# A change to a kernel

A Trainium2 kernel in raw Bass. Each change is traced through the code before it is run; then its result is given, and at the end why.

## The inputs

From the reference program:

~~~python
kernel_name = 'mk_seq_postln_d1_jaxref_r4_5794e5'
~~~

The reference program's inputs, by name, type and shape:

~~~text
L0_attn_x: float32 [16, 512, 256]
L0_attn_w_in: float32 [768, 256]
L0_attn_w_out: float32 [256, 256]
L0_ffn_wf: float32 [256, 256]
L0_ffn_uf: float32 [256, 256]
L0_ffn_bf: float32 [256]
L0_ffn_wi: float32 [256, 256]
L0_ffn_ui: float32 [256, 256]
L0_ffn_bi: float32 [256]
L0_ffn_wc: float32 [256, 256]
L0_ffn_uc: float32 [256, 256]
L0_ffn_bc: float32 [256]
L0_ffn_wo: float32 [256, 256]
L0_ffn_uo: float32 [256, 256]
L0_ffn_bo: float32 [256]
L0_ffn_in_c: float32 [256]
~~~

## The kernel

This version passes the check below. Parts that the changes do not touch are left out, as marked.

~~~python
import numpy as np
import concourse.bass as bass
from concourse import mybir
from contextlib import ExitStack
B, S, E = 16, 512, 256
H = 16
D = E // H
WIN = 128
NB = S // WIN
KC = E // 128
QUADS = H // 4
EPS = 1e-5
MASKED = -1e30
ROWS_Q = ((0, 0, 2), (2 * D, 0, 1))
ROWS_K = ((0, 0, 1), (D, 0, 2))
ROW_TILE = 3 * D
N_TILES = 8
ROW_BIAS = ROW_TILE + N_TILES
ROW_MAX = ROW_BIAS + 2
K_MAXIMA = ROW_MAX
K_SCORES = ROW_MAX + 1
PITCH = D + 1
VCOLS = H * PITCH + 16
STACK_DMAS = 8
PEELED = 6
MAXROW_DMAS = 2
def build(nc, x, xt, w_in, w_out, w_gates, u_gates, b_gates, w_o, u_o, b_o, in_c, pos_bias, tile_rows, out):
    F32, F32R, BF16 = mybir.dt.float32, mybir.dt.float32r, mybir.dt.bfloat16
    ACT, ALU, AX = mybir.ActivationFunctionType, mybir.AluOpType, mybir.AxisListType
    ctx = ExitStack()
    with ctx:
        def sb(name, shape, dt=F32):
            return ctx.enter_context(nc.sbuf_tensor(name, shape, dt))
        def sem(name):
            return ctx.enter_context(nc.semaphore(name))
# ... lines 36 to 41 left out
        Qs = sb("Qs", [128, H // 2, S], F32R)
        Ks = sb("Ks", [128, H // 2, S], F32R)
        qk_parts = sb("qk_parts", [128, 2, 2, 2, S], F32R)
        Vp = sb("Vp", [128, NB, VCOLS])
        Pt = sb("Pt", [128, 4, 2 * S])
        xt_raw = sb("xt_raw", [128, KC, S])
        xT = sb("xT", [128, 2, KC, S], F32R)
        max_q = sb("max_q", [128, 16])
# ... lines 50 to 70 left out
        bo_sb = sb("bo_sb", [128, E])
        minus_half = sb("minus_half", [128, NB])
        ident = sb("ident", [128, 128])
        ident_bf = sb("ident_bf", [128, 128], BF16)
        ident_r = sb("ident_r", [128, 128], F32R)
        mask = sb("mask", [128, 2, 2, 32], BF16)
        pos_raw = sb("pos_raw", [H, S])
        pos_parts = sb("pos_parts", [H, 2, S], F32R)
        tiles_raw = sb("tiles_raw", [N_TILES, 2, S])
        tiles_r = sb("tiles_r", [N_TILES, 2, S], F32R)
        banks = [ctx.enter_context(nc.psum_tensor(f"bank{i}", [128, S], F32)) for i in range(8)]
        MX, SC, CTX = banks[0:2], banks[2:4], banks[4]
        X, Y, Z = banks[5:8]
# ... lines 84 to 89 left out
        x1_dram = nc.dram_tensor("x1_dram", [B, S, E], F32).ap()
        parts_dram = nc.dram_tensor("parts_dram", [2, 2, H // 2, 2, D, S], F32).ap()
        tok = "(n p) e -> p n e"
        win_in, weights_in, small_in, pos_in = sem("win_in"), sem("weights_in"), sem("small_in"), sem("pos_in")
# ... lines 94 to 97 left out
        posrow = sem("posrow")
        out_sem = [sem(f"out{i}") for i in range(4)]
        const_ready, const_step, mem_ready, v_ones, w_hi, w_lo, c_init = (
            sem(n) for n in ("const_ready", "const_step", "mem_ready", "v_ones", "w_hi", "w_lo", "c_init"))
        pos_split, pos_hi, c0_hi, c0_lo = sem("pos_split"), sem("pos_hi"), sem("c0_hi"), sem("c0_lo")
        waits_passed = sem("waits_passed")
        bias_ready = sem("bias_ready")
        mx_ready, sc_ready, mt_ready, pv_ready, ct_ready, v_ready, qk_ready, ot_ready, op_ready, xt_ready, f_ready = (
            sem(n) for n in ("mx_ready", "sc_ready", "mt_ready", "pv_ready", "ct_ready", "v_ready", "qk_ready",
                             "ot_ready", "op_ready", "xt_ready", "f_ready"))
        exp_done, ctx_done, maxrow_done, v_done, qkhi_done, othi_done, x1hi_done, gate_done, chi_done, xhi_done = (
            sem(n) for n in ("exp_done", "ctx_done", "maxrow_done", "v_done", "qkhi_done", "othi_done", "x1hi_done",
                             "gate_done", "chi_done", "xhi_done"))
        red_done, rden_done, o_done, qklo_done, otlo_done, y_done, stat_done, mv_done, x1_done = (
            sem(n) for n in ("red_done", "rden_done", "o_done", "qklo_done", "otlo_done", "y_done",
                             "stat_done", "mv_done", "x1_done"))
# ... lines 114 to 121 left out
        STAGED = ((Win, w_stage[:, 0:1536]), (Wout, w_stage[:, 1536:2048]), (Wg, w_stage[:, 2048:3584]),
                  (Wo, w_stage[:, 3584:4096]), (Ug, gate[:, :, :].rearrange("p a b -> p (a b)")), (Uo, ctx_raw[:, :]))
        own_wait = (nc.gpsimd.engine, nc.sync.engine)
        def real(t):
            return not isinstance(t, int) or 0 <= t < B
        def wait(eng, s, per, t, k):
            if isinstance(t, int):
                if t < 0:
                    return
                k, t = (per, B - 1) if t >= B else (k, t)
                if per * t + k <= 0:
                    return
            eng.wait_ge(s, per * t + k)
            if not isinstance(t, int) and eng.engine in own_wait:
                stand_alone(eng)
        def stand_alone(eng):
            eng.sem_inc(waits_passed, 1)
        def before(t, g):
            return (t, g - 1) if g else (t - 1, QUADS - 1)
        def freed(eng, t, *users):
            for s, per, dt, k in (users if isinstance(t, int) else users[:1]):
                wait(eng, s, per, t + dt, k)
        LAST_GATES = (*MX, *SC, CTX)
        def gate_bank(t, k, bank):
            return LAST_GATES[k] if isinstance(t, int) and t == B - 1 and k < len(LAST_GATES) else bank
        def head(g, hh):
            h = 4 * g + hh
            return 64 * (h % 2), h // 2
        def steps(eng, step, last=B):
            for t in range(PEELED):
                step(t, t // 4, t % 4)
            rounds = (last - PEELED) // 4
            with eng.Fori(0, rounds) as r:
                for i in range(PEELED, PEELED + 4):
                    step(4 * r + i, r + i // 4, i % 4)
            for t in range(4 * rounds + PEELED, B):
                step(t, t // 4, t % 4)
        @block.sync
        def _(sp):
            v = "(c p) n -> p c n"
            sp.dma_start(xt_raw[:, :, :], xt[0].rearrange("(c p) s -> p c s", p=128)).then_inc(xt_in, 16)
            sp.dma_start(w_stage[:, 0:1536].rearrange("p (c n) -> p c n", c=KC), w_in.rearrange(v, p=128)).then_inc(win_in, 16)
            sp.dma_start(pos_raw[:, :], pos_bias).then_inc(pos_in, 16)
            sp.dma_start(tiles_raw[:, :, :], tile_rows).then_inc(pos_in, 16)
            sp.dma_start(bias_raw[:, :, :], b_gates).then_inc(small_in, 16)
            sp.dma_start(inc_sb[:, :], in_c).then_inc(small_in, 16)
            sp.dma_start(bo_sb[:, :], b_o).then_inc(small_in, 16)
            sp.dma_start(w_stage[:, 1536:2048].rearrange("p (c n) -> p c n", c=KC), w_out.rearrange(v, p=128)).then_inc(weights_in, 16)
            sp.dma_start(w_stage[:, 2048:3584].rearrange("p (c n) -> p c n", c=KC), w_gates.rearrange(v, p=128)).then_inc(weights_in, 16)
            sp.dma_start(w_stage[:, 3584:4096].rearrange("p (c n) -> p c n", c=KC), w_o.rearrange(v, p=128)).then_inc(weights_in, 16)
            sp.dma_start(gate[:, :, :].rearrange("p a b -> p (a b)").rearrange("p (c n) -> p c n", c=KC),
                         u_gates.rearrange(v, p=128)).then_inc(weights_in, 16)
            sp.dma_start(ctx_raw[:, :].rearrange("p (c n) -> p c n", c=KC), u_o.rearrange(v, p=128)).then_inc(weights_in, 16)
            def constant_rows():
                sp.wait_ge(pos_split, 2)
                for par in range(2):
                    r = 64 * par + ROW_TILE
                    for which, dst in enumerate((Qs, Ks)):
                        sp.dma_start(dst[r:r + N_TILES, :, :].bitcast(F32),
                                     tiles_r[:, which, :].bitcast(F32).unsqueeze(1).to_broadcast([N_TILES, H // 2, S])).then_inc(posrow, 16)
                    for part in range(2):
                        r = 64 * par + ROW_BIAS + part
                        sp.dma_start(Ks[r:r + 1, :, :].bitcast(F32),
                                     pos_parts[H // 2 * par:H // 2 * (par + 1), part, :].bitcast(F32)).then_inc(posrow, 16)
            def parts_to_dram(t, c):
                wait(sp, stacked[c], 16 * STACK_DMAS, t - 1, 16 * STACK_DMAS)
                for which in range(2):
                    wait(sp, qklo_done, 4, t, 2 * c + which + 1)
                    for part in range(2):
                        sp.dma_start(parts_dram[c, which, :, part, :, :],
                                     qk_parts[:, c, which, part, :].bitcast(F32)).then_inc(parts_out[c][which], 16)
            def stack(t, c):
                wait(sp, sc_ready, 32, t - 1, 16 * c + 16)
                for which in range(2):
                    wait(sp, parts_out[c][which], 32, t, 32)
                for which, (dst, groups) in enumerate(((Qs, ROWS_Q), (Ks, ROWS_K))):
                    src = parts_dram[c, which].rearrange("(b o) l d s -> o (l d) b s", o=2)
                    for odd in range(2):
                        for r, part, n in groups:
                            sp.dma_start(dst[64 * odd + r:64 * odd + r + n * D, 4 * c:4 * c + 4, :].bitcast(F32),
                                         src[odd, part * D:(part + n) * D, :, :]).then_inc(stacked[c], 16)
            def max_to_stack(t, g):
                wait(sp, maxrow_done, 4, t, g + 1)
                for odd in range(2):
                    r = 64 * odd + ROW_MAX
                    sp.dma_start(Qs[r:r + 1, 2 * g:2 * g + 2, :].bitcast(F32),
                                 max_rows[8 * odd:8 * odd + 8, :].bitcast(F32)).then_inc(maxrow[g], 16)
            def iteration(t):
                if real(t + 1):
                    wait(sp, xlo_done, 2, t, 2)
                    sp.dma_start(xt_raw[:, :, :], xt[t + 1].rearrange("(c p) s -> p c s", p=128)).then_inc(xt_in, 16)
                if real(t - 1):
                    wait(sp, y_done, 2, t - 2, 2)
                    sp.dma_start(x_res[:, :, :], x[t - 1].rearrange(tok, p=128)).then_inc(xres_in, 16)
                if real(t):
                    max_to_stack(t, 0)
                    parts_to_dram(t, 1)
                    stack(t, 1)
                    max_to_stack(t, 1)
                if real(t - 1):
                    wait(sp, x1_done, 4, t - 1, 4)
                    sp.dma_start(x1_dram[t - 1].rearrange(tok, p=128), y[:, :, :]).then_inc(x1_out, 16)
                if real(t):
                    if real(t + 1):
                        parts_to_dram(t + 1, 0)
                    max_to_stack(t, 2)
                    if real(t + 1):
                        stack(t + 1, 0)
                    max_to_stack(t, 3)
# ... lines 231 to 243 left out
            def load(t, i):
                sp.dma_start(ring[i], x1_dram[t].rearrange(tok, p=128)).then_inc(x1_in[i], 16)
# ... lines 246 to 259 left out
        def _(pool):
            gp = nc.gpsimd
            gp.memset(Qs[:, :, :].bitcast(F32), 1.0).then_inc(mem_ready, 1)
            gp.memset(ident[:, :], 0.0).then_inc(const_step, 1)
            gp.memset(mask[:, :, :, :], 0.0).then_inc(const_step, 1)
            gp.memset(minus_half[:, :], -0.5).then_inc(const_step, 1)
            pool.wait_ge(const_step, 3)
            gp.affine_select(out=ident[:, :], in_=ident[:, :], compare_op=ALU.not_equal, fill=1.0, base=0,
                             pattern=[[-1, 128]], channel_multiplier=1).then_inc(const_step, 1)
            gp.memset(mask[:, 0, 0, :], MASKED).then_inc(const_step, 1)
            for m in range(4):
                own, prev = mask[32 * m:32 * m + 32, :, 1, :], mask[32 * m:32 * m + 32, 1, 0, :]
                pool.wait_ge(const_step, 5 + 2 * m)
                gp.affine_select(out=own, in_=own, compare_op=ALU.is_ge, fill=MASKED, base=0,
                                 pattern=[[0, 2], [-1, 32]], channel_multiplier=1).then_inc(const_step, 1)
                pool.wait_ge(const_step, 6 + 2 * m)
                gp.affine_select(out=prev, in_=prev, compare_op=ALU.is_ge, fill=MASKED, base=0,
                                 pattern=[[1, 32]], channel_multiplier=-1).then_inc(const_step, 1)
            pool.wait_ge(const_step, 13)
            gp.tensor_copy(ident_bf[:, :], ident[:, :]).then_inc(const_ready, 1)
            gp.tensor_copy(ident_r[:, :], ident[:, :]).then_inc(const_ready, 1)
            gp.memset(Vp[:, :, :], 1.0).then_inc(v_ones, 1)
            def window(t, g, hh):
                p4 = Pt[:, hh, :].rearrange("p (j c) -> p j c", c=256)
                wait(pool, exp_done, 32, t, 8 * g + 2 * hh + 2)
                gp.affine_select(out=p4[:, :, 0:128], in_=p4[:, :, 0:128], compare_op=ALU.is_ge, fill=0.0, base=0,
                                 pattern=[[0, 4], [1, 128]], channel_multiplier=-1)
                gp.affine_select(out=p4[:, 0:3, 128:256], in_=p4[:, 0:3, 128:256], compare_op=ALU.is_ge, fill=0.0, base=0,
                                 pattern=[[0, 3], [-1, 128]], channel_multiplier=1).then_inc(masked_done, 1)
            def inverse_std(t):
                wait(pool, mv_done, 4, t, 4)
                gp.tensor_scalar(var_eps[:, :], mean_var[:, 0, :, 1], EPS, None, ALU.add).then_inc(vareps_done, 1)
                wait(pool, vareps_done, 1, t, 1)
                wait(pool, x1_done, 4, t - 1, 4)
                gp.tensor_tensor(rstd[:, 0, :], var_eps[:, :], minus_half[:, :], ALU.pow).then_inc(rstd_done, 1)
            def iteration(t):
                for g in range(QUADS):
                    pt, pg = before(t, g)
                    if real(pt):
                        for hh in range(4):
                            window(pt, pg, hh)
                    if g == 1 and real(t - 1):
                        inverse_std(t - 1)
# ... lines 303 to 327 left out
        def _(act):
            sc = nc.scalar
            def weights_hi(n):
                dst, src = STAGED[n]
                sc.activation(dst[:, 0, :, :].rearrange("p a b -> p (a b)"), src, ACT.Copy).then_inc(w_hi, 1)
            def x_hi(t, c):
                if c == 0:
                    wait(act, xt_in, 16, t, 16)
                    wait(act, v_ready, 2, t - 1, 2)
                sc.activation(xT[:, 0, c, :], xt_raw[:, c, :], ACT.Copy).then_inc(xhi_done, 1)
            def qk_hi(t, k, bank):
                wait(act, parts_out[k // 2][k % 2], 32, t - 1, 32)
                wait(act, qk_ready, 4, t, k + 1)
                sc.activation(qk_parts[:, k // 2, k % 2, 0, :], bank[:, :], ACT.Copy,
                              scale=float(D) ** -0.5 if k % 2 == 0 else 1.0).then_inc(qkhi_done, 1)
            def v_out(t, half, bank):
                if half == 0:
                    wait(act, pv_ready, 4, t - 1, 4)
                wait(act, v_ready, 2, t, half + 1)
                sc.activation(Vp[:, 2 * half:2 * half + 2, 0:H * PITCH].rearrange("p n (h d) -> p n h d", d=PITCH)[:, :, :, 0:D],
                              bank[:, :].rearrange("p (n h d) -> p n h d", n=2, h=H), ACT.Copy).then_inc(v_done, 1)
            def exps(t, g, hh):
                if hh == 0:
                    wait(act, pv_ready, 4, t, g)
                for a, n in enumerate((S, S - WIN)):
                    wait(act, sc_ready, 32, t, 8 * g + 2 * hh + a + 1)
                    sc.activation(Pt[:, hh, S * a:S * a + n], SC[a][:, 0:n], ACT.Exp).then_inc(exp_done, 1)
            def max_row(t, g):
                pt, pg = before(t, g)
                wait(act, maxrow[pg], 16 * MAXROW_DMAS, pt, 16 * MAXROW_DMAS)
                wait(act, mt_ready, 4, t, g + 1)
                sc.activation(max_rows[:, :], CTX[0:16, 0:128], ACT.Copy, scale=-1.0).then_inc(maxrow_done, 1)
            def ctx_out(t, g):
                wait(act, pv_ready, 4, t, g + 1)
                wait(act, ct_ready, 4, t, g)
                sc.activation(ctx_raw[:, :], CTX[:, :], ACT.Copy).then_inc(ctx_done, 1)
            def ot_hi(t, c, bank):
                if c == 0:
                    wait(act, op_ready, 2, t - 1, 2)
                wait(act, ot_ready, 2, t, c + 1)
                sc.activation(oT[:, 0, c, :], bank[:, :], ACT.Copy).then_inc(othi_done, 1)
            def x1_hi(t, c, bank):
                if c == 0:
                    wait(act, f_ready, 6, t - 1, 6)
                wait(act, xt_ready, 2, t, c + 1)
                sc.activation(x1T[:, 0, c, :], bank[:, :], ACT.Copy).then_inc(x1hi_done, 1)
# ... lines 374 to 383 left out
            def c_hi(t):
                wait(act, f_ready, 6, t, 6)
                for j in range(KC):
                    wait(act, c_done, 2, t, j + 1)
                    sc.activation(cT[:, 0, j, :], c2[:, j, :], ACT.Copy, scale=0.5).then_inc(chi_done, 1)
            def iteration(t):
                p1, p2, n1, now = real(t - 1), real(t - 2), real(t + 1), real(t)
                if p1: exps(t - 1, 3, 0)
                if p2: gates(t - 2, 4, Y)
                if p1: exps(t - 1, 3, 1)
                if p2: gates(t - 2, 5, Z)
                if p1: exps(t - 1, 3, 2)
                if now: qk_hi(t, 2, X)
                if p1: exps(t - 1, 3, 3)
                if now: max_row(t, 0)
                if now: qk_hi(t, 3, Y)
                if p1: ctx_out(t - 1, 3)
                if p2: c_hi(t - 2)
                if now: exps(t, 0, 0)
                if now: v_out(t, 0, X)
                if now: exps(t, 0, 1)
                if p1:
                    ot_hi(t - 1, 0, Z)
                    ot_hi(t - 1, 1, X)
                if now: exps(t, 0, 2)
                if now: v_out(t, 1, Y)
                if n1: x_hi(t + 1, 0)
                if now: exps(t, 0, 3)
                if n1: x_hi(t + 1, 1)
                if now: max_row(t, 1)
                if now: ctx_out(t, 0)
                if now: exps(t, 1, 0)
                if now: exps(t, 1, 1)
                if n1: qk_hi(t + 1, 0, Z)
                if now: exps(t, 1, 2)
                if p1:
                    x1_hi(t - 1, 0, Y)
                    x1_hi(t - 1, 1, Z)
                if now: exps(t, 1, 3)
                if n1: qk_hi(t + 1, 1, X)
                if now: max_row(t, 2)
                if p1: gates(t - 1, 0, Y)
                if now: ctx_out(t, 1)
                if now: exps(t, 2, 0)
                if now: exps(t, 2, 1)
                if p1: gates(t - 1, 1, X)
                if now: exps(t, 2, 2)
                if p1: gates(t - 1, 2, Y)
                if now: exps(t, 2, 3)
                if now: max_row(t, 3)
                if now: ctx_out(t, 2)
                if p1: gates(t - 1, 3, X)
# ... lines 436 to 450 left out
                x_hi(0, c)
            act.wait_ge(win_in, 16)
            weights_hi(0)
            act.wait_ge(pos_in, 32)
            sc.activation(tiles_r[:, :, :], tiles_raw[:, :, :], ACT.Copy).then_inc(pos_split, 1)
            sc.activation(pos_parts[:, 0, :], pos_raw[:, :], ACT.Copy).then_inc(pos_hi, 1)
            qk_hi(0, 0, Z)
            qk_hi(0, 1, X)
# ... lines 459 to 463 left out
            for j in range(KC):
                sc.activation(cT[:, 0, j, :], c2[:, j, :], ACT.Copy, scale=0.5).then_inc(c0_hi, 1)
            act.wait_ge(v_ones, 1)
            act.wait_ge(w_lo, 6)
# ... lines 468 to 474 left out
            def hi2(t, i):
                if not isinstance(t, int) or t >= 2:
                    act.wait_ge(o2_ready, 2 * t - 2)
                for c in range(KC):
                    act.wait_ge(t2_ready, 2 * t + (c + 1))
                    sc.activation(parts2[i][:, 0, c, :], banks[2 * i + c][:, :], ACT.Copy).then_inc(t2hi, 1)
# ... lines 481 to 490 left out
            def layernorm2(t, i):
                act.wait_ge(sh2, t + 1)
                z = z_ring[i % 4]
                for n in range(NB):
                    sc.activation(z[:, n, :], z[:, n, :], ACT.Identity, bias=shift[:, i % 2, n:n + 1],
                                  scale=rstd[:, i % 2, n:n + 1]).then_inc(fin2, 1)
# ... lines 497 to 504 left out
        def _(dve):
            ve = nc.vector
            def minus_hi(out_, in_, hi, scale=1.0):
                return ve.scalar_tensor_tensor(out_, in_, scale, hi.bitcast(F32), op0=ALU.mult, op1=ALU.subtract)
            def weights_lo(n):
                dst, src = STAGED[n]
                dve.wait_ge(w_hi, n + 1)
                minus_hi(dst[:, 1, :, :].rearrange("p a b -> p (a b)"), src,
                         dst[:, 0, :, :].rearrange("p a b -> p (a b)")).then_inc(w_lo, 1)
            def x_lo(t, c):
                wait(dve, xhi_done, 2, t, c + 1)
                minus_hi(xT[:, 1, c, :], xt_raw[:, c, :], xT[:, 0, c, :]).then_inc(xlo_done, 1)
            def qk_lo(t, k, bank):
                wait(dve, qkhi_done, 4, t, k + 1)
                minus_hi(qk_parts[:, k // 2, k % 2, 1, :], bank[:, :], qk_parts[:, k // 2, k % 2, 0, :],
                         float(D) ** -0.5 if k % 2 == 0 else 1.0).then_inc(qklo_done, 1)
            def maxima(t, g, hh):
                if hh == 0:
                    wait(dve, mt_ready, 4, t, g)
                for a in range(2):
                    wait(dve, mx_ready, 32, t, 8 * g + 2 * hh + a + 1)
                    at = 8 * (hh % 2) + 4 * (hh // 2) + 2 * a
                    ve.tensor_reduce(out=max_q[:, at:at + 2],
                                     in_=MX[a][:, :].rearrange("p (n k) -> p n k", n=2), axis=AX.X, op=ALU.max).then_inc(red_done, 1)
            def normalise(t, g, bank):
                c4 = bank[:, :].rearrange("p (n h d) -> p n h d", n=NB, h=4)
                wait(dve, ct_ready, 4, t, g + 1)
                wait(dve, o_done, 4, t, g)
                ve.reciprocal(rden[:, :].rearrange("p (n h) -> p n h", n=NB), c4[:, :, :, D]).then_inc(rden_done, 1)
                wait(dve, rden_done, 4, t, g + 1)
                wait(dve, ot_ready, 2, t - 1, 2)
                o4 = o_tok[:, :, 4 * D * g:4 * D * (g + 1)].rearrange("p n (h d) -> p n h d", h=4)
                r4 = rden[:, :].rearrange("p (n h) -> p n h", n=NB).unsqueeze(3).to_broadcast([128, NB, 4, D])
                ve.tensor_tensor(o4, c4[:, :, :, 0:D], r4, ALU.mult).then_inc(o_done, 1)
            def ot_lo(t, c, bank):
                wait(dve, othi_done, 2, t, c + 1)
                minus_hi(oT[:, 1, c, :], bank[:, :], oT[:, 0, c, :]).then_inc(otlo_done, 1)
# ... lines 542 to 557 left out
            def layernorm(t):
                wait(dve, rstd_done, 1, t, 1)
                for n in range(NB):
                    ve.tensor_scalar(y[:, n, :], y[:, n, :], mean_var[:, 0, n, 0:1], rstd[:, 0, n:n + 1],
                                     ALU.subtract, ALU.mult).then_inc(x1_done, 1)
            def x1_lo(t, c, bank):
                wait(dve, x1hi_done, 2, t, c + 1)
                minus_hi(x1T[:, 1, c, :], bank[:, :], x1T[:, 0, c, :]).then_inc(x1lo_done, 1)
# ... lines 566 to 574 left out
            def c_lo(t):
                for j in range(KC):
                    wait(dve, chi_done, 2, t, j + 1)
                    minus_hi(cT[:, 1, j, :], c2[:, j, :], cT[:, 0, j, :], 0.5).then_inc(clo_done, 1)
            def iteration(t):
                p1, p2, n1, now = real(t - 1), real(t - 2), real(t + 1), real(t)
                if now:
                    for hh in range(4):
                        maxima(t, 0, hh)
                if p1: normalise(t - 1, 2, Z)
                if now: qk_lo(t, 2, X)
                if p2: update(t - 2, 1)
                if now: qk_lo(t, 3, Y)
                if now: maxima(t, 1, 0)
                if p1: normalise(t - 1, 3, Z)
                if p2: c_lo(t - 2)
                if now: maxima(t, 1, 1)
                if p1:
                    ot_lo(t - 1, 0, Z)
                    ot_lo(t - 1, 1, X)
                if now: maxima(t, 1, 2)
                if now: maxima(t, 1, 3)
                if n1: x_lo(t + 1, 0)
                if p1: residual(t - 1, 0, Z)
                if n1: x_lo(t + 1, 1)
                if p1: residual(t - 1, 1, X)
                if p1: statistics(t - 1)
                if now: maxima(t, 2, 0)
                if now: normalise(t, 0, Y)
                if now: maxima(t, 2, 1)
                if p1: layernorm(t - 1)
                if n1: qk_lo(t + 1, 0, Z)
                if now: maxima(t, 2, 2)
                if p1:
                    x1_lo(t - 1, 0, Y)
                    x1_lo(t - 1, 1, Z)
                if now: maxima(t, 2, 3)
                if n1: qk_lo(t + 1, 1, X)
                if now:
                    for hh in range(4):
                        maxima(t, 3, hh)
                    normalise(t, 1, Z)
                if p1: update(t - 1, 0)
# ... lines 618 to 659 left out
            def lo2(t, i):
                for c in range(KC):
                    dve.wait_ge(t2hi, 2 * t + (c + 1))
                    minus_hi(parts2[i][:, 1, c, :], banks[2 * i + c][:, :], parts2[i][:, 0, c, :]).then_inc(t2lo, 1)
            def finish(t, rnd, i):
# ... lines 665 to 676 left out
                for n in range(NB):
                    dve.wait_ge(st2, 4 * t + (n + 1))
                    stand_alone(dve)
                    ve.bn_aggr(mean_var[:, i % 2, n, :], stats[:, n, :]).then_inc(mv2, 1)
            lo2(0, 0)
            lo2(1, 1)
            for a in range(2):
                dve.wait_ge(cu_ready, a + 1)
                ve.tensor_tensor(x_hidden[:, a, :].rearrange("p (n e) -> p n e", n=2), banks[6 + a][:, :].rearrange("p (n e) -> p n e", n=2),
                                 bo_sb[:, :].unsqueeze(1).to_broadcast([128, 2, E]), ALU.add).then_inc(cu_sum, 1)
            for a in range(2):
                dve.wait_ge(cuhi_done, a + 1)
# ... lines 689 to 691 left out
        @block.tensor
        def _(pe):
            te = nc.tensor
            TOGETHER = ((0, 0), (0, 1), (0, 2), (1, 0), (1, 1), (2, 2), (3, 2))
            PASSES = ((0, 0), (0, 1), (1, 0))
            def product(out_, pairs, s, first=True, last=True):
                todo = [(w(a), m(b)) for w, m in pairs for a, b in PASSES]
                for n, (w, m) in enumerate(todo):
                    ins = te.matmul(out_, w, m, start=(first and n == 0), stop=(last and n == len(todo) - 1))
                if s is not None:
                    ins.then_inc(s, 1)
            def masked_scores(t, g, hh):
                base, blk = head(g, hh)
                if hh == 0:
                    wait(pe, stacked[g // 2], 16 * STACK_DMAS, t, 16 * STACK_DMAS)
                q, k = Qs[base:base + K_MAXIMA, blk, :], Ks[base:base + K_MAXIMA, blk, :]
                for halves in ((0, 1),) if (g, hh) in TOGETHER else ((0,), (1,)):
                    for a in halves:
                        wait(pe, red_done, 32, t, 8 * g + 2 * hh + a - 1)
                        for n in (2 * a, 2 * a + 1):
                            keys = k[:, (n - 1) * WIN:(n + 1) * WIN] if n else k[:, 0:WIN].unsqueeze(1).to_broadcast([K_MAXIMA, 2, WIN])
                            te.matmul(MX[a][:, 256 * (n % 2):256 * (n % 2) + 256], q[:, n * WIN:(n + 1) * WIN], keys,
                                      start=(n % 2 == 0), stop=False, skip_group_check=True)
                    for a in halves:
                        for m in range(4):
                            cut = MX[a][32 * m:32 * m + 32, :].rearrange("p (n c) -> p n c", n=4)[:, :, 32 * m:32 * m + 32]
                            edge = mask[:, :, :, :].rearrange("p n b c -> p (n b) c") if a == 0 else \
                                mask[:, 1, :, :].unsqueeze(1).to_broadcast([128, 2, 2, 32])
                            ins = te.matmul(cut, ident_bf[:, 32 * m:32 * m + 32], edge, start=False, stop=True, skip_group_check=True)
                        ins.then_inc(mx_ready, 1)
            def max_transpose(t, g):
                wait(pe, red_done, 32, t, 8 * g + 8)
                wait(pe, ctx_done, 4, t, g - 1)
                te.transpose(CTX[0:16, 0:128], max_q[:, :], ident[:, :]).then_inc(mt_ready, 1)
            def scores(t, g, hh):
                base, blk = head(g, hh)
                if hh == 0:
                    wait(pe, maxrow[g], 16 * MAXROW_DMAS, t, 16 * MAXROW_DMAS)
                q, k = Qs[base:base + K_SCORES, blk, :], Ks[base:base + K_SCORES, blk, :]
                for a in range(2):
                    wait(pe, exp_done, 32, t, 8 * g + 2 * hh + a - 1)
                    for j in (2 * a, 2 * a + 1):
                        width = min(2 * WIN, S - j * WIN)
                        ins = te.matmul(SC[a][:, 256 * (j % 2):256 * (j % 2) + width], k[:, j * WIN:(j + 1) * WIN],
                                        q[:, j * WIN:j * WIN + width], start=True, stop=True)
                    ins.then_inc(sc_ready, 1)
            def values(t, g, slot_t):
                wait(pe, masked_done, 16, t, 4 * g + 4)
                if g == 0:
                    wait(pe, v_done, 2, t, 2)
                nt, ng = (t, g + 1) if g < 3 else (slot_t, 0)
                if real(nt):
                    wait(pe, maxrow_done, 4, nt, ng + 1)
                else:
                    wait(pe, ctx_done, 4, t, g)
                for j in range(NB):
                    width = min(2 * WIN, S - j * WIN)
                    for hh in range(4):
                        h = 4 * g + hh
                        ins = te.matmul(CTX[32 * hh:32 * hh + 32, j * WIN:j * WIN + width], Vp[:, j, PITCH * h:PITCH * h + 32],
                                        Pt[:, hh, 256 * j:256 * j + width], start=(j == 0), stop=(j == NB - 1),
                                        skip_group_check=True)
                ins.then_inc(pv_ready, 1)
            def ctx_transpose(t, g, bank):
                wait(pe, ctx_done, 4, t, g + 1)
                for n in range(NB):
                    ins = te.transpose(bank[:, WIN * n:WIN * (n + 1)], ctx_raw[:, WIN * n:WIN * (n + 1)], ident[:, :])
                ins.then_inc(ct_ready, 1)
            def project_qk(t, k, bank):
                wait(pe, xlo_done, 2, t, 2)
                col = E * (k % 2) + 128 * (k // 2)
                product(bank[:, :], [(lambda a, c=c: Win[:, a, c, col:col + 128], lambda b, c=c: xT[:, b, c, :])
                                     for c in range(KC)], qk_ready)
            def project_v(t, half, bank):
                for n in (2 * half, 2 * half + 1):
                    product(bank[:, E * (n % 2):E * (n % 2) + E],
                            [(lambda a, c=c: xT[:, a, c, n * WIN:(n + 1) * WIN], lambda b, c=c: Win[:, b, c, 2 * E:3 * E])
                             for c in range(KC)], v_ready if n % 2 else None)
            def o_transpose(t, c, bank):
                wait(pe, o_done, 4, t, 4)
                for n in range(NB):
                    ins = te.transpose(bank[:, WIN * n:WIN * (n + 1)], o_tok[:, n, 128 * c:128 * c + 128], ident[:, :])
                ins.then_inc(ot_ready, 1)
            def project_out(t, half, bank):
                wait(pe, otlo_done, 2, t, 2)
                for n in (2 * half, 2 * half + 1):
                    product(bank[:, E * (n % 2):E * (n % 2) + E],
                            [(lambda a, c=c: oT[:, a, c, n * WIN:(n + 1) * WIN], lambda b, c=c: Wout[:, b, c, :])
                             for c in range(KC)], op_ready if n % 2 else None)
            def x1_transpose(t, c, bank):
                wait(pe, x1_done, 4, t, 4)
                for n in range(NB):
                    ins = te.transpose(bank[:, WIN * n:WIN * (n + 1)], y[:, n, 128 * c:128 * c + 128], ident[:, :])
                ins.then_inc(xt_ready, 1)
            def gate_pairs(k, weight, operand):
                col = E * (k % 3) + 128 * (k // 3)
                return [(lambda a, c=c: weight[:, a, c, col:col + 128], lambda b, c=c: operand[:, b, c, :]) for c in range(KC)]
            def last_gates_of_state(gates_of):
                pe.wait_ge(clo_done, 2 * (B - 1))
                pe.wait_ge(red_done, 32 * B)
                pe.wait_ge(exp_done, 32 * B)
                pe.wait_ge(ctx_done, 4 * B)
                for k in gates_of:
                    product(LAST_GATES[k][:, :], gate_pairs(k, Ug, cT), None, last=False)
            def gate_product(t, k, bank):
                if k == 0:
                    wait(pe, x1lo_done, 2, t, 2)
                    wait(pe, clo_done, 2, t - 1, 2)
                if gate_bank(t, k, bank) is bank:
                    product(bank[:, :], gate_pairs(k, Ug, cT) + gate_pairs(k, Wg, x1T), f_ready)
                else:
                    product(gate_bank(t, k, bank)[:, :], gate_pairs(k, Wg, x1T), f_ready, first=False)
            def iteration(t):
                p1, p2, n1, now = real(t - 1), real(t - 2), real(t + 1), real(t)
                def attend(g, hh):
                    pt, pg = before(t, g)
                    if now:
                        masked_scores(t, g, hh)
                    if real(pt):
                        scores(pt, pg, hh)
                attend(0, 0)
                if p2:
                    freed(pe, t, (gate_done, 6, -2, 3), (gate_done, 6, -2, 1), (x1lo_done, 2, -2, 1))
# ... lines 815 to 931 left out
                last_gates_of_state((3, 4))
                for k in range(4):
                    gate_product(t, k, None)
            pe.wait_ge(const_ready, 2)
            pe.wait_ge(w_lo, 1)
            project_qk(0, 0, Z)
            project_qk(0, 1, X)
            pe.wait_ge(posrow, 16 * 8)
            iteration(0)
            pe.wait_ge(w_lo, 6)
            pe.wait_ge(c0_lo, 2)
# ... lines 943 to 988 left out
def kernel(L0_attn_x, L0_attn_w_in, L0_attn_w_out, L0_ffn_wf, L0_ffn_uf, L0_ffn_bf, L0_ffn_wi, L0_ffn_ui, L0_ffn_bi,
           L0_ffn_wc, L0_ffn_uc, L0_ffn_bc, L0_ffn_wo, L0_ffn_uo, L0_ffn_bo, L0_ffn_in_c):
    import concourse.bacc as bacc
    from concourse.bass_utils import run_bass_kernel_spmd
    def rows(a):
        return np.ascontiguousarray(a)
    slopes = np.exp2(-(np.arange(H, dtype=np.float32) + 1.0) * 8.0 / H).astype(np.float32)
    positions = np.arange(S, dtype=np.float32) - S // 2
    tile = np.arange(S) // 32
    behind = (tile[None, :] - np.arange(N_TILES)[:, None]) % N_TILES
    left_out = np.where(behind > 4, np.float32(MASKED), np.float32(0))
    in_tile = (tile[None, :] % N_TILES == np.arange(N_TILES)[:, None]).astype(np.float32)
    tile_rows = np.ascontiguousarray(np.stack([left_out, in_tile], axis=1).astype(np.float32))
    arrays = {
        "x": rows(L0_attn_x),
        "xt": rows(np.transpose(L0_attn_x, (0, 2, 1))),
# ... lines 1005 to 1011 left out
        "b_o": rows(np.broadcast_to(np.reshape(L0_ffn_bo, (1, E)), (128, E))),
        "in_c": rows(np.transpose(np.reshape(L0_ffn_in_c, (KC, 128)))),
        "pos_bias": -np.concatenate([slopes[0::2], slopes[1::2]])[:, None] * positions[None, :],
        "tile_rows": tile_rows,
    }
    nc = bacc.Bacc("TRN2", target_bir_lowering=False, num_devices=1)
    args = [nc.dram_tensor(f"in_{n}", a.shape, mybir.dt.from_np(a.dtype), kind="ExternalInput").ap() for n, a in arrays.items()]
    result = nc.dram_tensor("result", (B, S, E), mybir.dt.float32, kind="ExternalOutput").ap()
# ... lines 1020 to 1023 left out
~~~

## The check

Each version is built for the chip and then run in the instruction-level simulator with its race detector on. The run must end, and the outputs must be finite and agree with the reference within bounds. A version can fail by a data race, a semaphore race, a deadlock, NaN or inf, wrong values, a read of memory that it has not written, or a refusal by the build. The simulator fills memory that was never written with NaN and refuses most reads of bytes that still belong to an earlier tile.

## Change 1, to the kernel above

~~~diff
--- before.py
+++ after.py
@@ -24,6 +24,7 @@
 STACK_DMAS = 8
 PEELED = 6
 MAXROW_DMAS = 2
+POSROW_DMAS = 8
 def build(nc, x, xt, w_in, w_out, w_gates, u_gates, b_gates, w_o, u_o, b_o, in_c, pos_bias, tile_rows, out):
     F32, F32R, BF16 = mybir.dt.float32, mybir.dt.float32r, mybir.dt.bfloat16
     ACT, ALU, AX = mybir.ActivationFunctionType, mybir.AluOpType, mybir.AxisListType
@@ -71,9 +72,8 @@
         bo_sb = sb("bo_sb", [128, E])
         minus_half = sb("minus_half", [128, NB])
         ident = sb("ident", [128, 128])
-        ident_bf = sb("ident_bf", [128, 128], BF16)
         ident_r = sb("ident_r", [128, 128], F32R)
-        mask = sb("mask", [128, 2, 2, 32], BF16)
+        mask = sb("mask", [128, 2 * WIN])
         pos_raw = sb("pos_raw", [H, S])
         pos_parts = sb("pos_parts", [H, 2, S], F32R)
         tiles_raw = sb("tiles_raw", [N_TILES, 2, S])
@@ -144,9 +144,8 @@
         LAST_GATES = (*MX, *SC, CTX)
         def gate_bank(t, k, bank):
             return LAST_GATES[k] if isinstance(t, int) and t == B - 1 and k < len(LAST_GATES) else bank
-        def head(g, hh):
-            h = 4 * g + hh
-            return 64 * (h % 2), h // 2
+        def pair_half(s):
+            return s // 2, s % 2
         def steps(eng, step, last=B):
             for t in range(PEELED):
                 step(t, t // 4, t % 4)
@@ -261,27 +260,22 @@
             gp = nc.gpsimd
             gp.memset(Qs[:, :, :].bitcast(F32), 1.0).then_inc(mem_ready, 1)
             gp.memset(ident[:, :], 0.0).then_inc(const_step, 1)
-            gp.memset(mask[:, :, :, :], 0.0).then_inc(const_step, 1)
+            gp.memset(mask[:, :], 0.0).then_inc(const_step, 1)
             gp.memset(minus_half[:, :], -0.5).then_inc(const_step, 1)
             pool.wait_ge(const_step, 3)
             gp.affine_select(out=ident[:, :], in_=ident[:, :], compare_op=ALU.not_equal, fill=1.0, base=0,
                              pattern=[[-1, 128]], channel_multiplier=1).then_inc(const_step, 1)
-            gp.memset(mask[:, 0, 0, :], MASKED).then_inc(const_step, 1)
-            for m in range(4):
-                own, prev = mask[32 * m:32 * m + 32, :, 1, :], mask[32 * m:32 * m + 32, 1, 0, :]
-                pool.wait_ge(const_step, 5 + 2 * m)
-                gp.affine_select(out=own, in_=own, compare_op=ALU.is_ge, fill=MASKED, base=0,
-                                 pattern=[[0, 2], [-1, 32]], channel_multiplier=1).then_inc(const_step, 1)
-                pool.wait_ge(const_step, 6 + 2 * m)
-                gp.affine_select(out=prev, in_=prev, compare_op=ALU.is_ge, fill=MASKED, base=0,
-                                 pattern=[[1, 32]], channel_multiplier=-1).then_inc(const_step, 1)
-            pool.wait_ge(const_step, 13)
-            gp.tensor_copy(ident_bf[:, :], ident[:, :]).then_inc(const_ready, 1)
+            own, prev = mask[:, WIN:2 * WIN], mask[:, 0:WIN]
+            gp.affine_select(out=own, in_=own, compare_op=ALU.is_ge, fill=MASKED, base=0,
+                             pattern=[[-1, WIN]], channel_multiplier=1).then_inc(const_ready, 1)
+            gp.affine_select(out=prev, in_=prev, compare_op=ALU.is_ge, fill=MASKED, base=0,
+                             pattern=[[1, WIN]], channel_multiplier=-1).then_inc(const_ready, 1)
+            pool.wait_ge(const_step, 4)
             gp.tensor_copy(ident_r[:, :], ident[:, :]).then_inc(const_ready, 1)
             gp.memset(Vp[:, :, :], 1.0).then_inc(v_ones, 1)
             def window(t, g, hh):
                 p4 = Pt[:, hh, :].rearrange("p (j c) -> p j c", c=256)
-                wait(pool, exp_done, 32, t, 8 * g + 2 * hh + 2)
+                wait(pool, exp_done, 32, t, 8 * g + 4 * (hh // 2) + 3 + hh % 2)
                 gp.affine_select(out=p4[:, :, 0:128], in_=p4[:, :, 0:128], compare_op=ALU.is_ge, fill=0.0, base=0,
                                  pattern=[[0, 4], [1, 128]], channel_multiplier=-1)
                 gp.affine_select(out=p4[:, 0:3, 128:256], in_=p4[:, 0:3, 128:256], compare_op=ALU.is_ge, fill=0.0, base=0,
@@ -346,12 +340,14 @@
                 wait(act, v_ready, 2, t, half + 1)
                 sc.activation(Vp[:, 2 * half:2 * half + 2, 0:H * PITCH].rearrange("p n (h d) -> p n h d", d=PITCH)[:, :, :, 0:D],
                               bank[:, :].rearrange("p (n h d) -> p n h d", n=2, h=H), ACT.Copy).then_inc(v_done, 1)
-            def exps(t, g, hh):
-                if hh == 0:
+            def exps(t, g, s):
+                pair, a = pair_half(s)
+                n = S - WIN * a
+                if s == 0:
                     wait(act, pv_ready, 4, t, g)
-                for a, n in enumerate((S, S - WIN)):
-                    wait(act, sc_ready, 32, t, 8 * g + 2 * hh + a + 1)
-                    sc.activation(Pt[:, hh, S * a:S * a + n], SC[a][:, 0:n], ACT.Exp).then_inc(exp_done, 1)
+                for odd in range(2):
+                    wait(act, sc_ready, 32, t, 8 * g + 2 * s + odd + 1)
+                    sc.activation(Pt[:, 2 * pair + odd, S * a:S * a + n], SC[odd][:, 0:n], ACT.Exp).then_inc(exp_done, 1)
             def max_row(t, g):
                 pt, pg = before(t, g)
                 wait(act, maxrow[pg], 16 * MAXROW_DMAS, pt, 16 * MAXROW_DMAS)
@@ -518,14 +514,20 @@
                 wait(dve, qkhi_done, 4, t, k + 1)
                 minus_hi(qk_parts[:, k // 2, k % 2, 1, :], bank[:, :], qk_parts[:, k // 2, k % 2, 0, :],
                          float(D) ** -0.5 if k % 2 == 0 else 1.0).then_inc(qklo_done, 1)
-            def maxima(t, g, hh):
-                if hh == 0:
+            def maxima(t, g, s):
+                pair, a = pair_half(s)
+                if s == 0:
                     wait(dve, mt_ready, 4, t, g)
-                for a in range(2):
-                    wait(dve, mx_ready, 32, t, 8 * g + 2 * hh + a + 1)
-                    at = 8 * (hh % 2) + 4 * (hh // 2) + 2 * a
-                    ve.tensor_reduce(out=max_q[:, at:at + 2],
-                                     in_=MX[a][:, :].rearrange("p (n k) -> p n k", n=2), axis=AX.X, op=ALU.max).then_inc(red_done, 1)
+                for odd in range(2):
+                    wait(dve, mx_ready, 32, t, 8 * g + 2 * s + odd + 1)
+                    if not isinstance(t, int):
+                        stand_alone(dve)
+                    for n in (2 * a, 2 * a + 1):
+                        at, keys = 8 * odd + 4 * pair + n, slice(0 if n else WIN, 2 * WIN)
+                        raw = MX[odd][:, 256 * (n % 2):256 * (n % 2) + 256][:, keys]
+                        ins = ve.tensor_tensor_reduce(out=raw, in0=raw, in1=mask[:, keys], scale=1.0, scalar=MASKED,
+                                                      op0=ALU.add, op1=ALU.max, accum_out=max_q[:, at:at + 1])
+                    ins.then_inc(red_done, 1)
             def normalise(t, g, bank):
                 c4 = bank[:, :].rearrange("p (n h d) -> p n h d", n=NB, h=4)
                 wait(dve, ct_ready, 4, t, g + 1)
@@ -692,7 +694,6 @@
         @block.tensor
         def _(pe):
             te = nc.tensor
-            TOGETHER = ((0, 0), (0, 1), (0, 2), (1, 0), (1, 1), (2, 2), (3, 2))
             PASSES = ((0, 0), (0, 1), (1, 0))
             def product(out_, pairs, s, first=True, last=True):
                 todo = [(w(a), m(b)) for w, m in pairs for a, b in PASSES]
@@ -700,41 +701,40 @@
                     ins = te.matmul(out_, w, m, start=(first and n == 0), stop=(last and n == len(todo) - 1))
                 if s is not None:
                     ins.then_inc(s, 1)
-            def masked_scores(t, g, hh):
-                base, blk = head(g, hh)
-                if hh == 0:
+            def raw_scores(t, g, s):
+                pair, a = pair_half(s)
+                if s == 0:
                     wait(pe, stacked[g // 2], 16 * STACK_DMAS, t, 16 * STACK_DMAS)
-                q, k = Qs[base:base + K_MAXIMA, blk, :], Ks[base:base + K_MAXIMA, blk, :]
-                for halves in ((0, 1),) if (g, hh) in TOGETHER else ((0,), (1,)):
-                    for a in halves:
-                        wait(pe, red_done, 32, t, 8 * g + 2 * hh + a - 1)
-                        for n in (2 * a, 2 * a + 1):
-                            keys = k[:, (n - 1) * WIN:(n + 1) * WIN] if n else k[:, 0:WIN].unsqueeze(1).to_broadcast([K_MAXIMA, 2, WIN])
-                            te.matmul(MX[a][:, 256 * (n % 2):256 * (n % 2) + 256], q[:, n * WIN:(n + 1) * WIN], keys,
-                                      start=(n % 2 == 0), stop=False, skip_group_check=True)
-                    for a in halves:
-                        for m in range(4):
-                            cut = MX[a][32 * m:32 * m + 32, :].rearrange("p (n c) -> p n c", n=4)[:, :, 32 * m:32 * m + 32]
-                            edge = mask[:, :, :, :].rearrange("p n b c -> p (n b) c") if a == 0 else \
-                                mask[:, 1, :, :].unsqueeze(1).to_broadcast([128, 2, 2, 32])
-                            ins = te.matmul(cut, ident_bf[:, 32 * m:32 * m + 32], edge, start=False, stop=True, skip_group_check=True)
-                        ins.then_inc(mx_ready, 1)
+                for n in (2 * a, 2 * a + 1):
+                    keys = slice(0 if n else WIN, 2 * WIN)
+                    for odd in range(2):
+                        if n == 2 * a:
+                            wait(pe, red_done, 32, t, 8 * g + 2 * s + odd - 1)
+                        rows = slice(64 * odd, 64 * odd + K_MAXIMA)
+                        first = (n - 1) * WIN + keys.start
+                        ins = te.matmul(MX[odd][:, 256 * (n % 2):256 * (n % 2) + 256][:, keys],
+                                        Qs[rows, 2 * g + pair, n * WIN:(n + 1) * WIN], Ks[rows, 2 * g + pair, first:(n + 1) * WIN],
+                                        start=True, stop=True)
+                        if n % 2:
+                            ins.then_inc(mx_ready, 1)
             def max_transpose(t, g):
                 wait(pe, red_done, 32, t, 8 * g + 8)
                 wait(pe, ctx_done, 4, t, g - 1)
                 te.transpose(CTX[0:16, 0:128], max_q[:, :], ident[:, :]).then_inc(mt_ready, 1)
-            def scores(t, g, hh):
-                base, blk = head(g, hh)
-                if hh == 0:
+            def scores(t, g, s):
+                pair, a = pair_half(s)
+                if s == 0:
                     wait(pe, maxrow[g], 16 * MAXROW_DMAS, t, 16 * MAXROW_DMAS)
-                q, k = Qs[base:base + K_SCORES, blk, :], Ks[base:base + K_SCORES, blk, :]
-                for a in range(2):
-                    wait(pe, exp_done, 32, t, 8 * g + 2 * hh + a - 1)
-                    for j in (2 * a, 2 * a + 1):
-                        width = min(2 * WIN, S - j * WIN)
-                        ins = te.matmul(SC[a][:, 256 * (j % 2):256 * (j % 2) + width], k[:, j * WIN:(j + 1) * WIN],
-                                        q[:, j * WIN:j * WIN + width], start=True, stop=True)
-                    ins.then_inc(sc_ready, 1)
+                for j in (2 * a, 2 * a + 1):
+                    width = min(2 * WIN, S - j * WIN)
+                    for odd in range(2):
+                        if j == 2 * a:
+                            wait(pe, exp_done, 32, t, 8 * g + 2 * s + odd - 1)
+                        rows = slice(64 * odd, 64 * odd + K_SCORES)
+                        ins = te.matmul(SC[odd][:, 256 * (j % 2):256 * (j % 2) + width], Ks[rows, 2 * g + pair, j * WIN:(j + 1) * WIN],
+                                        Qs[rows, 2 * g + pair, j * WIN:j * WIN + width], start=True, stop=True)
+                        if j % 2:
+                            ins.then_inc(sc_ready, 1)
             def values(t, g, slot_t):
                 wait(pe, masked_done, 16, t, 4 * g + 4)
                 if g == 0:
@@ -803,12 +803,12 @@
                     product(gate_bank(t, k, bank)[:, :], gate_pairs(k, Wg, x1T), f_ready, first=False)
             def iteration(t):
                 p1, p2, n1, now = real(t - 1), real(t - 2), real(t + 1), real(t)
-                def attend(g, hh):
+                def attend(g, s):
                     pt, pg = before(t, g)
                     if now:
-                        masked_scores(t, g, hh)
+                        raw_scores(t, g, s)
                     if real(pt):
-                        scores(pt, pg, hh)
+                        scores(pt, pg, s)
                 attend(0, 0)
                 if p2:
                     freed(pe, t, (gate_done, 6, -2, 3), (gate_done, 6, -2, 1), (x1lo_done, 2, -2, 1))
@@ -932,11 +932,11 @@
                 last_gates_of_state((3, 4))
                 for k in range(4):
                     gate_product(t, k, None)
-            pe.wait_ge(const_ready, 2)
+            pe.wait_ge(const_ready, 3)
             pe.wait_ge(w_lo, 1)
             project_qk(0, 0, Z)
             project_qk(0, 1, X)
-            pe.wait_ge(posrow, 16 * 8)
+            pe.wait_ge(posrow, 16 * POSROW_DMAS)
             iteration(0)
             pe.wait_ge(w_lo, 6)
             pe.wait_ge(c0_lo, 2)
~~~

### Trace

1. The hunks in order.
 - `POSROW_DMAS = 8`: names the literal in `pe.wait_ge(posrow, 16 * 8)`.
 - `ident_bf` goes; `mask` becomes `[128, 2 * WIN]` F32.
 - `head` gives way to `pair_half(s) = (s // 2, s % 2)`.
 - Pool setup: one 256-column mask; `const_step` ends at 4 instead of 13, `const_ready` at 3 instead of 2.
 - `window`: new `exp_done` threshold.
 - `exps`, `maxima`: a step is one pair of heads and one half; the bank is chosen by `odd`. `maxima` uses `tensor_tensor_reduce` in place in PSUM, with `max_q` as accumulator.
 - `masked_scores` becomes `raw_scores`, without mask matmuls; `scores` is regrouped alike; `TOGETHER` goes.
 - `attend` is renamed through; PE waits for `const_ready` 3.

2. Mask setup. The removed waits are `const_step` 5 to 13. Does anything still need them? `pool.wait_ge(const_step, 3)` requires all three memsets, so `mask`, `ident` and `minus_half` are complete. The ident select makes `const_step` 4. `own` is columns 128:256 and `prev` is 0:128: disjoint, each in place, reading only memset zeros. `pool.wait_ge(const_step, 4)` precedes `tensor_copy(ident_r, ident)`, so that read-after-write has a semaphore. Three increments go to `const_ready`, and a wait for 3 needs them all, whatever the order.

3. DVE reads `mask` with no `const_ready` wait among the printed lines. Who orders it? DVE waits for `mx_ready`, raised by PE matmuls issued after `pe.wait_ge(const_ready, 3)` and `iteration(0)`. The chain Pool, PE, DVE covers the read.

4. Mask values. `own` evaluates q - k >= 0, so keys up to the query keep 0. `prev` evaluates k - q >= 0, so distance at most 128. `window` keeps query >= key in the own block and key >= query in the next, the same set. The `tile_rows` term still lies in rows 48..55, within `K_MAXIMA` = 58, and adds -1e30 where `behind > 4`. A doubled mask gives -2e30, finite in fp32. Every query keeps its diagonal, so the maximum is real and the start value `scalar=MASKED` never wins.

5. `raw_scores` indices. For n=0: `keys` = 128:256, `first` = -128 + 128 = 0, Ks columns 0:128, output MX columns 128:256. For n=1: `first` = 0, Ks 0:256, MX 256:512. For n=2: Ks 128:384, MX 0:256. For n=3: Ks 256:512, MX 256:512. `maxima` reads the same slices, so the unwritten MX columns 0:128 at a=0 are not read. Each matmul is a complete group; the second `start=True` clears bits but not data, as the Trainium skill's PSUM page states, and nothing accumulates later.

6. Row tiles. Rows 0..57 write MX[0] and rows 64..121 write MX[1]. Neighbouring PE matmuls from different row tiles now alternate; do they meet in one bank? `odd` selects both the row tile and the bank, in `raw_scores` and in `scores`. Two row tiles never share a bank here.

7. MX handshake. Each step raises `mx_ready` twice, at odd n, for odd=0 and then odd=1: values 8g+2s+1 and 8g+2s+2. DVE waits for 8g+2s+odd+1, a match. `red_done` also rises twice per step. PE waits for 8g+2s+odd-1 before n=2a. At g=0, s=1: bank 0 needs 1 and bank 1 needs 2, exactly the step-0 reductions. At g=1, s=0: 7 and 8, the last of group 0. At s=3, the values are 8g+5 and 8g+6. The 32-per-t total holds, so `max_transpose` at 8g+8 and `last_gates_of_state` at 32B remain right.

8. Only the second reduction of a step increments `red_done`. Could the first still touch MX or `max_q`? VectorE's queue is strict FIFO and the increment fires on completion of the later instruction. The vector page warns that a following instruction not held may start before the pipe is empty, and that same-engine read-after-write is unsafe. These two share no read-after-write: their MX slices and `max_q` columns are disjoint. Both stream through the same pipe, so the later completion should cover the earlier; the page does not word that as a completion rule, and a small doubt stays.

9. `max_q` columns: `at` = 8·odd + 4·pair + n covers 0..15 once per group. Rows 8·odd.. with pair and n match `max_to_stack`, which sends them to blocks 2g:2g+2; Qs block `2 * g + pair` equals the old h // 2. Overwriting is held by the s=0 wait for `mt_ready` at 4t+g.

10. Legality of the reduction. One input is in PSUM and one in SBUF, within the one-PSUM-input limit; the output is fp32 in PSUM, a 4-byte dtype. In-place access is the same pattern for `out` and `in0`. With only one SBUF tensor input, the two-quadrant hang does not apply. For a register `t`, `stand_alone(dve)` follows the wait, as in the printed part of `finish`. Whether the builder takes all keywords of `tensor_tensor_reduce` the Trainium skill does not say; nothing printed argues against it.

11. `scores` and `exps`. For j=2, SC[odd] columns 0:256; for j=3, width 128 at 256:384; `exps` at a=1 reads 0:384. At a=0 both writes fill 512. `sc_ready` is 8g+2s+odd+1 on both sides. PE waits for `exp_done` 8g+2s+odd-1, the prior use of the same bank. Ks partitions `64 * odd` to `64 * odd + 59` include the max row, behind `maxrow[g]`.

12. `window` threshold. Head hh finishes at s = 2(hh//2)+1, odd = hh%2: count 8g+4(hh//2)+3+hh%2. That gives 3, 4, 7, 8 for hh 0..3, the formula in the code. Earlier heads' columns are written by smaller counts. Pt columns 896:1024 stay outside both selects and outside `values`.

13. Deadlock? PE now waits for `red_done` 8g+2s before raising `mx_ready` for odd=0 of step s. That count comes from step s-1, whose `mx_ready` is already raised and whose reductions DVE issues earlier. The `exp_done` wait is alike. The old calls needed the same counts before their end, with no other PE work between. Pool's later `window` waits only reach group totals that `values` needed anyway.

14. Stacking. `stack` waits for `sc_ready` 32(t-1)+16c+16, raised by the last odd=1 matmul of group 2c+1; earlier reads of Qs and Ks precede it in PE order. `raw_scores` stops at row 57, below `ROW_MAX` = 58, so a max-row DMA does not overlap it.

15. Space grows by 512 bytes per partition; no total can be formed. Parts of `iteration`, `finish` and setup are not printed, so a leftover use of `head` or `ident_bf` cannot be excluded, but no printed line has one.

16. Weighing: no fault found. The riskiest new access is the in-place PSUM reduction with a single increment per pair, closed by `ins.then_inc(red_done, 1)` against PE's `8 * g + 2 * s + odd - 1`. The remaining doubt is the builder's handling of that instruction. The version is expected to pass.

Verdict before the run: it passes the check (chance of passing: 83 in 100).

### Result

The version passed the check. It also gave the right result on a Trainium2 chip.

## Why change 1 passed

A near version failed with a data race:

~~~text
RaceCondition: Single-core race (core 0)
WRITE(masked) without proper synchronization with prior op WRITE(masked) which is DVE instruction #19, but this WRITE is only synchronized with DVE instructions through #11.
Prior Instruction I-2000 : DVE TENSOR_TENSOR_REDUCE_ADD_MAX wait:S[mx_ready]>=1 out=[dt.bfloat16@masked_set+128:[[256, 128], [1, 128]], dt.float32@max_q_set:[[16, 128], [1, 1]]] in=[dt.float32@bank0_set+128:[[512, 128], [1, 128]], dt.float32@mask_set+128:[[256, 128], [1, 128]], -1000000000000000000000000000000, 1] isa_opcode=174 verify=True op_name=TENSOR_TENSOR_REDUCE_ADD_MAX rd1_en=True subdim=0 shape=CustomDveShape.TTSS imm2=0.0 row=1 perf_max=0 stateful=False 
[cut]
~~~

From that version to this one (the hunks that bear on the fault; 7 others are left out):

~~~diff
--- before.py
+++ after.py
@@ -73,7 +75,8 @@
         ident_r = sb("ident_r", [128, 128], F32R)
         mask = sb("mask", [128, 2 * WIN])
-        masked = sb("masked", [128, 2 * WIN], BF16)
         pos_raw = sb("pos_raw", [H, S])
         pos_parts = sb("pos_parts", [H, 2, S], F32R)
+        tiles_raw = sb("tiles_raw", [N_TILES, 2, S])
+        tiles_r = sb("tiles_r", [N_TILES, 2, S], F32R)
         banks = [ctx.enter_context(nc.psum_tensor(f"bank{i}", [128, S], F32)) for i in range(8)]
         MX, SC, CTX = banks[0:2], banks[2:4], banks[4]
@@ -516,7 +525,7 @@
                     for n in (2 * a, 2 * a + 1):
                         at, keys = 8 * odd + 4 * pair + n, slice(0 if n else WIN, 2 * WIN)
-                        ins = ve.tensor_tensor_reduce(out=masked[:, keys], in0=MX[odd][:, 256 * (n % 2):256 * (n % 2) + 256][:, keys],
-                                                      in1=mask[:, keys], scale=1.0, scalar=MASKED, op0=ALU.add, op1=ALU.max,
-                                                      accum_out=max_q[:, at:at + 1])
+                        raw = MX[odd][:, 256 * (n % 2):256 * (n % 2) + 256][:, keys]
+                        ins = ve.tensor_tensor_reduce(out=raw, in0=raw, in1=mask[:, keys], scale=1.0, scalar=MASKED,
+                                                      op0=ALU.add, op1=ALU.max, accum_out=max_q[:, at:at + 1])
                     ins.then_inc(red_done, 1)
             def normalise(t, g, bank):
~~~

The change moves the `mask` addition from TensorE to an in-place VectorE reduction, `out=raw, in0=raw`. The easiest place to break is the discarded elementwise result, because `tensor_tensor_reduce` must write it somewhere.

The near version wrote it to one scratch, `out=masked[:, keys]`. The message's prior instruction writes `masked` from 128 for 128 columns, reading bank 0 under `mx_ready>=1`: odd=0, n=0. The later write is cut. It is likely n=1, whose `keys` 0:256 overlaps those columns with no wait between. The message states the rule: the write needs DVE order through #19 and had it only through #11. VectorE program order did not count as that order.

Here each result goes into its own MX slice. Within a bank the two slices are disjoint: 128:256 and 256:512 at a=0, 0:256 and 256:512 at a=1. The same bytes return only after `ins.then_inc(red_done, 1)`, PE's `wait(pe, red_done, 32, t, 8 * g + 2 * s + odd - 1)`, new matmuls and `mx_ready`. That loop orders each write after the previous one. `max_q` columns differ within a group, and the s=0 `mt_ready` wait separates groups. Whether the near version's overlap would harm a chip is not run.

The trace in hindsight. The forecast was right. Steps 7 to 9 decided it: disjoint MX slices, disjoint `max_q` columns, and `red_done` returning each bank to PE.

Step 11 is false in "Ks partitions `64 * odd` to `64 * odd + 59` include the max row, behind `maxrow[g]`". `max_to_stack` writes `Qs[r:r+1, ...]`, so `maxrow[g]` guards Qs; the last row of the slice is `64 * odd + 58`.

Step 13 is false in "with no other PE work between". Outside `TOGETHER`, the old code ran half 0's matmuls and raised `mx_ready` before the second wait. Its no-deadlock conclusion still follows from step s-1.

Step 8 is false in "Only the second reduction of a step increments `red_done`". A step has four reductions, two per bank, and the second of each bank's pair increments, so `red_done` rises twice per step, as step 7 says. Step 3 places the first `mx_ready` matmuls after `iteration(0)`; they are issued inside it, still after the `const_ready` wait.

The pass settles step 10's doubt about the builder and step 15's about leftover names; step 8's single increment was accepted by the race detector.

To carry over. When a fused reduction must also write an unwanted elementwise result, check where it lands: successive writes need disjoint bytes, or a wait or an explicit drain between them, even on one engine. Here the in-place PSUM slice inherits the `red_done`/`mx_ready` handshake.
